# A change to a kernel

A Trainium2 kernel in raw Bass. Each change is traced through the code before it is run; then its result is given, and at the end why.

## The kernel

This version passes the check below.

~~~python
from contextlib import ExitStack
import concourse.bass as bass
from concourse import mybir
ALU = mybir.AluOpType
ACT = mybir.ActivationFunctionType
AX_X = mybir.AxisListType.X
F32 = mybir.dt.float32
F32R = mybir.dt.float32r
F16 = mybir.dt.float16
BF16 = mybir.dt.bfloat16
U32 = mybir.dt.uint32
P = 128
TB = 4
RAW_SLOTS = 6
WT_SLOTS = 14
TP_BANKS = 3
ATT_SLOTS = 3
LEAD = 3
EPS = 1e-5
MASKED = -1e30
def plan_blocks(n_ctx, n_kv, n_q):
    blocks = [("ctx", i) for i in range(n_ctx)]
    blocks += [("k", i) for i in range(n_kv)] + [("v", i) for i in range(n_kv)]
    blocks += [("q", 0), ("q", 1)]
    for g in range(2, n_q):
        blocks += [("q", g), ("dense", g - 2)]
    return blocks + [("dense", n_q - 2), ("dense", n_q - 1)]
def perceiver_layer_kernel(nc: bass.Bass, x, ctx_in, w_qkv, w_dense, w_gate, w_up, w_down, out):
    _, S, D = x.shape
    SK = ctx_in.shape[1]
    HD = w_dense.shape[1]
    M = w_gate.shape[0]
    DH = 128
    KVD = (w_qkv.shape[0] - HD) // 2
    KVH = KVD // DH
    G = HD // KVD
    BW = TB * P
    assert S == P and D == BW and G == TB and SK % BW == 0 and M % (4 * 64) == 0
    SCALE = float(DH) ** -0.5
    NCTX, NKV, NQ = SK // BW, KVD // BW, HD // BW
    BLOCKS = plan_blocks(NCTX, NKV, NQ)
    NB = len(BLOCKS)
    NU = NB * TB
    last_unit = {k: b * TB + TB - 1 for b, k in enumerate(BLOCKS)}
    PC_IN = D // 4 // 64
    PC_DN = M // 4 // 64
    JG, JD = M // 32, D // 32
    NF = -(-PC_DN // 2)
    with ExitStack() as ctx:
        def sb(name, shape, dt=F32):
            return ctx.enter_context(nc.sbuf_tensor(name, shape, dt))
        def sem(name):
            return ctx.enter_context(nc.semaphore(name))
        raw = sb("raw", [P, RAW_SLOTS, TB, BW])
        wt_hi = sb("wt_hi", [P, WT_SLOTS, BW], F32R)
        wt_lo = sb("wt_lo", [P, WT_SLOTS, BW], F32R)
        ffn_wt = sb("ffn_wt", [P, 3, M * 2])
        x_sb = sb("x_sb", [P, D])
        x1_sb = sb("x1_sb", [P, D])
        xn_sb = sb("xn_sb", [P, D])
        xT_hi = sb("xT_hi", [P, TB, P], F32R)
        xT_lo = sb("xT_lo", [P, TB, P], F32R)
        kT_hi = sb("kT_hi", [P, KVH, P], F32R)
        kT_lo = sb("kT_lo", [P, KVH, P], F32R)
        v_hi = sb("v_hi", [P, KVH, P], F32R)
        v_lo = sb("v_lo", [P, KVH, P], F32R)
        qk_sb = sb("qk_sb", [P, BW])
        qT_hi = sb("qT_hi", [P, G * P], F32R)
        qT_lo = sb("qT_lo", [P, G * P], F32R)
        p_sb = sb("p_sb", [P, G, P])
        pn_sb = sb("pn_sb", [P, G, P])
        pT_hi = sb("pT_hi", [P, G * P], F32R)
        pT_lo = sb("pT_lo", [P, G * P], F32R)
        aT_hi = sb("aT_hi", [P, ATT_SLOTS, G, P], F32R)
        aT_lo = sb("aT_lo", [P, ATT_SLOTS, G, P], F32R)
        ident = sb("ident", [P, P])
        ident_b = sb("ident_b", [P, P], BF16)
        mask = sb("mask", [P, G, P], BF16)
        stats = sb("stats", [P, 3, 6])
        mv = sb("mv", [P, 3, 2])
        rstd = sb("rstd", [P, 3])
        var_eps = sb("var_eps", [P, 3])
        minus_half = sb("minus_half", [P, 1])
        x_max = sb("x_max", [P, NCTX])
        x_negmax = sb("x_negmax", [P, 2])
        x_sum = sb("x_sum", [P, NCTX])
        x_tot = sb("x_tot", [P, 2])
        s_max = sb("s_max", [P, NQ, G])
        s_negmax = sb("s_negmax", [P, NQ, G])
        s_sum = sb("s_sum", [P, NQ, G])
        s_inv = sb("s_inv", [P, NQ, G])
        flat = ffn_wt[:].rearrange("p a b -> p (a b)")
        xp_sb = flat[:, 0:SK].rearrange("p (b n) -> p b n", b=NCTX)
        xpT_sb = flat[:, SK:2 * SK].rearrange("p (b n) -> p b n", b=NCTX)
        GROW = M * 2
        area = raw[:].rearrange("p s t n -> p (s t n)")
        down_raw = area[:, 0:GROW]
        taken = [GROW]
        def carve(n, dt=F32):
            words = n if dt == F32 else n // 2
            v = area[:, taken[0]:taken[0] + words]
            taken[0] += words
            return v if dt == F32 else v.bitcast(dt)
        x2_sb = carve(D)
        x3T_hi = carve(TB * P, F16).rearrange("p (c t) -> p c t", c=TB)
        x3T_lo = carve(TB * P, F16).rearrange("p (c t) -> p c t", c=TB)
        silu_sb = [carve(BW) for _ in range(NF)]
        h_sb = [carve(BW) for _ in range(NF)]
        hT_rest = silu_sb
        hT_hi = [carve(BW, BF16) for _ in range(NF)]
        hT_mid = [carve(BW, BF16) for _ in range(NF)]
        hT_lo = [carve(BW, BF16) for _ in range(NF)]
        out_sb = carve(D)
        bank = [ctx.enter_context(nc.psum_tensor(f"bank{i}", [P, BW], F32)) for i in range(8)]
        tp = bank[0:TP_BANKS]
        x_scores = bank[3:3 + NCTX]
        x_out = bank[7]
        proj, scores, xpose, att_out, dense = bank[3:8]
        raw_landed = [sem(f"raw_landed{i}") for i in range(RAW_SLOTS)]
        x_landed = sem("x_landed")
        ffn_landed = [sem(f"ffn_landed{i}") for i in range(3)]
        out_stored = sem("out_stored")
        consts_ready = sem("consts_ready")
        unit_transposed = sem("unit_transposed")
        hi_ready = sem("hi_ready")
        lo_ready = sem("lo_ready")
        unit_used = sem("unit_used")
        var_ready = sem("var_ready")
        rstd_ready = sem("rstd_ready")
        norm_ready = sem("norm_ready")
        xpose_ready = sem("xpose_ready")
        xpose_hi_ready = sem("xpose_hi_ready")
        xpose_lo_ready = sem("xpose_lo_ready")
        x_negmax_ready = sem("x_negmax_ready")
        x_exp_ready = sem("x_exp_ready")
        x_pT_ready = sem("x_pT_ready")
        x_pT_copied = sem("x_pT_copied")
        x_pv_done = sem("x_pv_done")
        qk_copied = sem("qk_copied")
        v_hi_ready = sem("v_hi_ready")
        v_lo_ready = sem("v_lo_ready")
        scored = sem("scored")
        negmax_ready = sem("negmax_ready")
        exp_ready = sem("exp_ready")
        inv_ready = sem("inv_ready")
        probs_ready = sem("probs_ready")
        pT_ready = sem("pT_ready")
        pT_hi_ready = sem("pT_hi_ready")
        pT_lo_ready = sem("pT_lo_ready")
        att_ready = sem("att_ready")
        aT_hi_ready = sem("aT_hi_ready")
        aT_lo_ready = sem("aT_lo_ready")
        dve_done = sem("dve_done")
        ffn_wt_ready = [sem(f"ffn_wt_ready{i}") for i in range(3)]
        gate_ready = sem("gate_ready")
        up_ready = sem("up_ready")
        silu_ready = sem("silu_ready")
        h_ready = sem("h_ready")
        hT_ready = sem("hT_ready")
        hT_hi_ready = sem("hT_hi_ready")
        rest_ready = sem("rest_ready")
        hT_mid_ready = sem("hT_mid_ready")
        hT_lo_ready = sem("hT_lo_ready")
        down_done = sem("down_done")
        result_ready = sem("result_ready")
        def block_src(kind, i):
            if kind == "dense":
                return w_dense[:, i * BW:(i + 1) * BW].rearrange("(t p) n -> p t n", p=P)
            rows = {"ctx": ctx_in[0], "q": w_qkv[0:HD], "k": w_qkv[HD:HD + KVD], "v": w_qkv[HD + KVD:]}[kind]
            return rows[i * BW:(i + 1) * BW].rearrange("(t p) n -> p t n", p=P)
        ffn_raw = [ffn_wt[:, 1, :], ffn_wt[:, 2, :], down_raw]
        ffn_dram = [w_gate, w_up, w_down]
        ffn_pc = [PC_IN, PC_IN, PC_DN]
        ffn_j = [JG, JG, JD]
        ffn_step_j = [512 // (32 * pc) for pc in ffn_pc]
        ffn_ops = [j // s for j, s in zip(ffn_j, ffn_step_j)]
        def ffn_view(w, part):
            return ffn_wt[:, w, :].bitcast(F16).rearrange("p (c n h) -> p c n h", c=ffn_pc[w], h=2)[part]
        PROJ = [k for k in BLOCKS if k[0] in "kvq"]
        QK = [k for k in PROJ if k[0] != "v"]
        COPY, XPOSE, SCORE, PROBS, VALUES = 1, 2, 4, 7, 9
        X_AHEAD = NCTX * TB + LEAD + 2
        KV_AHEAD = RAW_SLOTS * TB
        PV_AHEAD = KV_AHEAD + TP_BANKS
        STEPS = range(NCTX * TB, NU)
        N_LN = 2
        def ended(step, lag):
            return [k for k in PROJ if last_unit[k] + lag == step]
        ffn_at = {}
        for n in range(ffn_ops[0]):
            ffn_at[TB * 10 + 3 * n] = (0, n)
        for n in range(ffn_ops[1]):
            ffn_at[TB * 15 + 2 + 3 * n] = (1, n)
        GATE_AT, UP_AT = 12, 15
        groups = [min(2, PC_DN - 2 * f) for f in range(NF)]
        gate_bank = [bank[i] for i in (0, 2, 4, 0)]
        up_bank = [bank[i] for i in (1, 3, 6, 1)]
        hT_bank = [bank[i] for i in (5, 2, 5, 2)]
        block = ctx.enter_context(nc.Block())
        @block.sync
        def _(sp):
            sp.dma_start(x_sb[:], x[0]).then_inc(x_landed, 16)
            def load_ffn(w):
                pc = ffn_pc[w]
                dst = ffn_raw[w].bitcast(F16).rearrange("p (j d) -> p j d", j=ffn_j[w])
                for i in range(4):
                    src = ffn_dram[w][:, i * pc * 64:(i + 1) * pc * 64].rearrange("(j b) d -> b j d", b=32)
                    sp.dma_start(dst[32 * i:32 * i + 32], src).then_inc(ffn_landed[w], 16)
            for b, (kind, i) in enumerate(BLOCKS):
                old = b - RAW_SLOTS
                if old >= 0 and BLOCKS[old][0] == "ctx":
                    sp.wait_ge(x_pv_done, old + 1)
                elif old >= 0:
                    sp.wait_ge(unit_transposed, TB * (old + 1))
                if b == GATE_AT:
                    sp.wait_ge(x_pv_done, NCTX)
                    load_ffn(0)
                if b == UP_AT:
                    load_ffn(1)
                sp.dma_start(raw[:, b % RAW_SLOTS], block_src(kind, i)).then_inc(raw_landed[b % RAW_SLOTS], 16)
            sp.wait_ge(unit_transposed, TB * (NB - RAW_SLOTS + 2))
            load_ffn(2)
            sp.wait_ge(result_ready, 1)
            sp.dma_start(out[0], out_sb).then_inc(out_stored, 16)
            sp.wait_ge(out_stored, 16)
        CONSTS = 7
        @block.gpsimd
        def _(pool):
            def inverse_root(k):
                pool.wait_ge(var_ready, k + 1)
                nc.gpsimd.tensor_tensor(rstd[:, k:k + 1], var_eps[:, k:k + 1], minus_half[:],
                                        ALU.pow).then_inc(rstd_ready, 1)
            nc.gpsimd.memset(minus_half[:], -0.5).then_inc(consts_ready, 1)
            nc.gpsimd.memset(ident[:], 0.0).then_inc(consts_ready, 1)
            nc.gpsimd.memset(ident_b[:], 0.0).then_inc(consts_ready, 1)
            nc.gpsimd.memset(mask[:], 0.0).then_inc(consts_ready, 1)
            pool.wait_ge(consts_ready, 4)
            for m in (ident, ident_b):
                nc.gpsimd.affine_select(out=m[:], in_=m[:], compare_op=ALU.not_equal, fill=1.0, base=0,
                                        pattern=[[-1, P]], channel_multiplier=1).then_inc(consts_ready, 1)
            nc.gpsimd.affine_select(out=mask[:], in_=mask[:], compare_op=ALU.is_ge, fill=MASKED, base=0,
                                    pattern=[[0, G], [-1, P]], channel_multiplier=1).then_inc(consts_ready, 1)
            inverse_root(0)
            inverse_root(1)
            for g in range(NQ):
                pool.wait_ge(inv_ready, g + 1)
                if g >= 1:
                    pool.wait_ge(pT_ready, g)
                nc.gpsimd.tensor_tensor(pn_sb[:], p_sb[:], s_inv[:, g, :].unsqueeze(2).to_broadcast([P, G, P]),
                                        ALU.mult).then_inc(probs_ready, 1)
            inverse_root(2)
        @block.tensor
        def _(pe):
            done = [0]
            def transposes_to(n):
                for u in range(done[0], min(n, NU)):
                    b, c = divmod(u, TB)
                    if c == 0:
                        pe.wait_ge(raw_landed[b % RAW_SLOTS], 16 * (b // RAW_SLOTS + 1))
                    if u >= TP_BANKS:
                        pe.wait_ge(lo_ready, u - TP_BANKS + 1)
                    for t in range(TB):
                        last = nc.tensor.transpose(tp[u % TP_BANKS][:, t * P:(t + 1) * P],
                                                   raw[:, b % RAW_SLOTS, t, c * P:(c + 1) * P], ident[:])
                    last.then_inc(unit_transposed, 1)
                done[0] = max(done[0], min(n, NU))
            def transpose4(dst, tile_of, signal):
                for t in range(TB):
                    last = nc.tensor.transpose(dst[:, t * P:(t + 1) * P], tile_of(t), ident[:])
                last.then_inc(signal, 1)
            def product(u):
                b, c = divmod(u, TB)
                kind, i = BLOCKS[b]
                first, final = c == 0, c == TB - 1
                if kind == "dense":
                    hi, lo, dst = aT_hi[:, i % ATT_SLOTS, c, :], aT_lo[:, i % ATT_SLOTS, c, :], dense
                    first, final = first and i == 0, final and i == NQ - 1
                    if c == 0:
                        pe.wait_ge(aT_lo_ready, i + 1)
                elif kind == "ctx":
                    hi, lo, dst = xT_hi[:, c, :], xT_lo[:, c, :], x_scores[i]
                    if u == 0:
                        pe.wait_ge(xpose_lo_ready, 1)
                else:
                    hi, lo, dst = xT_hi[:, c, :], xT_lo[:, c, :], proj
                    n = PROJ.index((kind, i))
                    if c == 0 and n == 0:
                        pe.wait_ge(xpose_lo_ready, 2)
                    elif c == 0 and PROJ[n - 1][0] == "v":
                        pe.wait_ge(v_lo_ready, PROJ[n - 1][1] + 1)
                    elif c == 0:
                        pe.wait_ge(qk_copied, QK.index(PROJ[n - 1]) + 1)
                pe.wait_ge(lo_ready, u + 1)
                w_hi, w_lo = wt_hi[:, u % WT_SLOTS, :], wt_lo[:, u % WT_SLOTS, :]
                nc.tensor.matmul(dst[:], hi, w_hi, start=first, stop=False)
                nc.tensor.matmul(dst[:], hi, w_lo, start=False, stop=False)
                nc.tensor.matmul(dst[:], lo, w_hi, start=False, stop=final).then_inc(unit_used, 1)
            pe.wait_ge(consts_ready, CONSTS)
            transposes_to(1)
            pe.wait_ge(norm_ready, 1)
            transpose4(bank[7], lambda t: xn_sb[:, t * P:(t + 1) * P], xpose_ready)
            for u in range(NCTX * TB):
                transposes_to(u + LEAD + 1)
                product(u)
            transposes_to(X_AHEAD)
            for b in range(NCTX):
                pe.wait_ge(x_exp_ready, b + 1)
                transpose4(x_scores[b], lambda t: xp_sb[:, b, t * P:(t + 1) * P], x_pT_ready)
            for b in range(NCTX):
                pe.wait_ge(x_pT_copied, b + 1)
                for t in range(TB):
                    mm = nc.tensor.matmul(x_out[:], xpT_sb[:, b, t * P:(t + 1) * P], raw[:, b % RAW_SLOTS, t, :],
                                          start=(b == 0 and t == 0), stop=(b == NCTX - 1 and t == TB - 1))
                mm.then_inc(x_pv_done, 1)
                if b == 0:
                    transposes_to(KV_AHEAD)
            transposes_to(PV_AHEAD)
            pe.wait_ge(norm_ready, 2)
            transpose4(xpose, lambda t: xn_sb[:, t * P:(t + 1) * P], xpose_ready)
            def transpose_qk(j):
                pe.wait_ge(qk_copied, j + 1)
                pe.wait_ge(xpose_lo_ready, N_LN + j)
                transpose4(xpose, lambda t: qk_sb[:, t * P:(t + 1) * P], xpose_ready)
            def score(g):
                pe.wait_ge(xpose_lo_ready, N_LN + NKV + g + 1)
                if g >= 1:
                    pe.wait_ge(pT_lo_ready, g)
                nc.tensor.matmul(scores[:], ident_b[:], mask[:].rearrange("p g t -> p (g t)"),
                                 start=True, stop=False)
                for h in range(G):
                    s = slice(h * P, (h + 1) * P)
                    nc.tensor.matmul(scores[:, s], qT_hi[:, s], kT_hi[:, g, :], start=False, stop=False)
                    nc.tensor.matmul(scores[:, s], qT_hi[:, s], kT_lo[:, g, :], start=False, stop=False)
                    mm = nc.tensor.matmul(scores[:, s], qT_lo[:, s], kT_hi[:, g, :], start=False,
                                          stop=(h == G - 1))
                mm.then_inc(scored, 1)
            def transpose_probs(g):
                pe.wait_ge(probs_ready, g + 1)
                transpose4(scores, lambda t: pn_sb[:, t, :], pT_ready)
            def values(g):
                pe.wait_ge(pT_lo_ready, g + 1)
                if g == 0:
                    pe.wait_ge(v_lo_ready, NKV)
                else:
                    pe.wait_ge(aT_lo_ready, g)
                nc.tensor.matmul(att_out[:], v_hi[:, g, :], pT_hi[:], start=True, stop=False)
                nc.tensor.matmul(att_out[:], v_hi[:, g, :], pT_lo[:], start=False, stop=False)
                nc.tensor.matmul(att_out[:], v_lo[:, g, :], pT_hi[:], start=False, stop=True).then_inc(att_ready, 1)
            for step in STEPS:
                transposes_to(step + LEAD + 1)
                for kind, i in ended(step, XPOSE):
                    if kind != "v":
                        transpose_qk(QK.index((kind, i)))
                for kind, i in ended(step, SCORE):
                    if kind == "q":
                        score(i)
                for kind, i in ended(step, PROBS):
                    if kind == "q":
                        transpose_probs(i)
                for kind, i in ended(step, VALUES):
                    if kind == "q":
                        values(i)
                product(step)
            pe.wait_ge(norm_ready, 3)
            transpose4(xpose, lambda t: xn_sb[:, t * P:(t + 1) * P], xpose_ready)
            def gate_up(f):
                n = 64 * groups[f]
                if f == 0:
                    pe.wait_ge(xpose_lo_ready, N_LN + len(QK) + 1)
                    for w in range(2):
                        pe.wait_ge(ffn_wt_ready[w], ffn_ops[w])
                if f == NF - 1:
                    pe.wait_ge(h_ready, 1)
                for w, dst, signal in ((0, gate_bank[f], gate_ready), (1, up_bank[f], up_ready)):
                    view = ffn_wt[:, w, :].bitcast(F16).rearrange("p (c i m h) -> p c i m h", c=PC_IN, i=4, h=2)
                    for c in range(TB):
                        mv_w = view[:, c // 2, :, 128 * f:128 * f + n, c % 2]
                        o = dst[:, 0:4 * n].rearrange("p (i m) -> p i m", i=4)
                        nc.tensor.matmul(o, x3T_hi[:, c, :], mv_w, start=(c == 0), stop=False)
                        mm = nc.tensor.matmul(o, x3T_lo[:, c, :], mv_w, start=False, stop=(c == TB - 1))
                    mm.then_inc(signal, 1)
            def transpose_h(f):
                pe.wait_ge(h_ready, f + 1)
                if f >= 2:
                    pe.wait_ge(rest_ready, f - 1)
                for t in range(2 * groups[f]):
                    last = nc.tensor.transpose(hT_bank[f][:, t * P:(t + 1) * P], h_sb[f][:, t * P:(t + 1) * P], ident[:])
                last.then_inc(hT_ready, 1)
            def down(f):
                if f == 0:
                    pe.wait_ge(ffn_wt_ready[2], ffn_ops[2])
                pe.wait_ge(hT_lo_ready, f + 1)
                view = ffn_wt[:, 2, :].bitcast(F16).rearrange("p (c n h) -> p c h n", c=PC_DN, h=2)
                for t in range(2 * groups[f]):
                    w = view[:, 2 * f + t // 2, t % 2, :]
                    for k, part in enumerate((hT_hi, hT_mid, hT_lo)):
                        mm = nc.tensor.matmul(x_out[:], part[f][:, t * P:(t + 1) * P], w,
                                              start=(f == 0 and t == 0 and k == 0),
                                              stop=(f == NF - 1 and t == 2 * groups[f] - 1 and k == 2))
                if f == NF - 1:
                    mm.then_inc(down_done, 1)
            for f in range(NF + 2):
                if f < NF:
                    gate_up(f)
                if 1 <= f <= NF:
                    transpose_h(f - 1)
                if f >= 2:
                    down(f - 2)
        @block.scalar
        def _(act):
            done = [0]
            def highs_to(n):
                for u in range(done[0], min(n, NU)):
                    act.wait_ge(unit_transposed, u + 1)
                    if u >= WT_SLOTS:
                        act.wait_ge(unit_used, u - WT_SLOTS + 1)
                    nc.scalar.activation(wt_hi[:, u % WT_SLOTS, :], tp[u % TP_BANKS][:], ACT.Copy).then_inc(hi_ready, 1)
                done[0] = max(done[0], min(n, NU))
            highs_to(1)
            act.wait_ge(xpose_ready, 1)
            nc.scalar.activation(xT_hi[:].rearrange("p c t -> p (c t)"), bank[7][:], ACT.Copy).then_inc(xpose_hi_ready, 1)
            for u in range(NCTX * TB):
                highs_to(u + LEAD + 1)
            highs_to(X_AHEAD)
            act.wait_ge(x_negmax_ready, 1)
            for b in range(NCTX):
                nc.scalar.activation(xp_sb[:, b, :], x_scores[b][:], ACT.Exp, bias=x_negmax[:, 0:1],
                                     accum_out=x_sum[:, b:b + 1]).then_inc(x_exp_ready, 1)
            highs_to(PV_AHEAD)
            act.wait_ge(xpose_ready, 2)
            nc.scalar.activation(xT_hi[:].rearrange("p c t -> p (c t)"), xpose[:], ACT.Copy).then_inc(xpose_hi_ready, 1)
            for step in STEPS:
                highs_to(step + LEAD + 1)
                for kind, i in ended(step, COPY):
                    act.wait_ge(unit_used, last_unit[kind, i] + 1)
                    if kind == "v":
                        nc.scalar.activation(v_hi[:, TB * i:TB * i + TB, :].rearrange("p h e -> p (h e)"), proj[:],
                                             ACT.Copy).then_inc(v_hi_ready, 1)
                    else:
                        j = QK.index((kind, i))
                        act.wait_ge(xpose_ready, N_LN + j)
                        nc.scalar.activation(qk_sb[:], proj[:], ACT.Copy).then_inc(qk_copied, 1)
                for kind, i in ended(step, XPOSE):
                    if kind == "v":
                        continue
                    act.wait_ge(xpose_ready, N_LN + QK.index((kind, i)) + 1)
                    if kind == "k":
                        hi = kT_hi[:, TB * i:TB * i + TB, :].rearrange("p h t -> p (h t)")
                    else:
                        hi = qT_hi[:]
                        if i >= 1:
                            act.wait_ge(scored, i)
                    nc.scalar.activation(hi, xpose[:], ACT.Copy).then_inc(xpose_hi_ready, 1)
                for kind, i in ended(step, SCORE):
                    if kind != "q":
                        continue
                    act.wait_ge(negmax_ready, i + 1)
                    if i >= 1:
                        act.wait_ge(probs_ready, i)
                    for h in range(G):
                        nc.scalar.activation(p_sb[:, h, :], scores[:, h * P:(h + 1) * P], ACT.Exp,
                                             bias=s_negmax[:, i, h:h + 1], scale=SCALE,
                                             accum_out=s_sum[:, i, h:h + 1]).then_inc(exp_ready, 1)
                for kind, i in ended(step, PROBS):
                    if kind != "q":
                        continue
                    act.wait_ge(pT_ready, i + 1)
                    if i >= 1:
                        act.wait_ge(att_ready, i)
                    nc.scalar.activation(pT_hi[:], scores[:], ACT.Copy).then_inc(pT_hi_ready, 1)
                for kind, i in ended(step, VALUES):
                    if kind != "q":
                        continue
                    act.wait_ge(att_ready, i + 1)
                    if i >= ATT_SLOTS:
                        act.wait_ge(unit_used, last_unit["dense", i - ATT_SLOTS] + 1)
                    nc.scalar.activation(aT_hi[:, i % ATT_SLOTS].rearrange("p h t -> p (h t)"), att_out[:],
                                         ACT.Copy).then_inc(aT_hi_ready, 1)
            act.wait_ge(xpose_ready, N_LN + len(QK) + 1)
            act.wait_ge(unit_transposed, NU)
            nc.scalar.activation(x3T_hi.rearrange("p c t -> p (c t)"), xpose[:], ACT.Copy).then_inc(xpose_hi_ready, 1)
            for f in range(NF + 1):
                if f < NF:
                    n = 256 * groups[f]
                    act.wait_ge(gate_ready, f + 1)
                    nc.scalar.activation(silu_sb[f][:, 0:n], gate_bank[f][:, 0:n], ACT.Silu).then_inc(silu_ready, 1)
                if f >= 1:
                    n = 256 * groups[f - 1]
                    act.wait_ge(hT_ready, f)
                    nc.scalar.activation(hT_hi[f - 1][:, 0:n], hT_bank[f - 1][:, 0:n], ACT.Copy).then_inc(hT_hi_ready, 1)
                    act.wait_ge(rest_ready, f)
                    nc.scalar.activation(hT_mid[f - 1][:, 0:n], hT_rest[f - 1][:, 0:n], ACT.Copy)\
                        .then_inc(hT_mid_ready, 1)
        @block.vector
        def _(dve):
            chain = [0]
            def link(ins):
                chain[0] += 1
                ins.then_inc(dve_done, 1)
                dve.wait_ge(dve_done, chain[0])
            done = [0]
            def lows_to(n):
                for u in range(done[0], min(n, NU)):
                    dve.wait_ge(hi_ready, u + 1)
                    nc.vector.tensor_tensor(wt_lo[:, u % WT_SLOTS, :], tp[u % TP_BANKS][:],
                                            wt_hi[:, u % WT_SLOTS, :].bitcast(F32), ALU.subtract).then_inc(lo_ready, 1)
                done[0] = max(done[0], min(n, NU))
            def paired(v, c):
                return v.rearrange("p (i c a h) -> p c h i a", i=4, c=c, h=2)
            def chunked(v, c):
                return v.rearrange("p (c h i a) -> p c h i a", c=c, h=2, i=4)
            def norm(k, src):
                link(nc.vector.bn_stats(stats[:, k, :], src))
                link(nc.vector.bn_aggr(mv[:, k, :], stats[:, k, :]))
                nc.vector.tensor_scalar(var_eps[:, k:k + 1], mv[:, k, 1:2], EPS, None, ALU.add).then_inc(var_ready, 1)
                dve.wait_ge(rstd_ready, k + 1)
                parts = [(xn_sb[:], src)]
                if k == 2:
                    parts = [(chunked(xn_sb[:], PC_IN)[:, c], paired(src, PC_IN)[:, c]) for c in range(PC_IN)]
                for dst, part in parts:
                    last = nc.vector.tensor_scalar(dst, part, mv[:, k, 0:1], rstd[:, k:k + 1], ALU.subtract, ALU.mult)
                last.then_inc(norm_ready, 1)
            def ffn_transpose(w, n):
                if n == 0:
                    dve.wait_ge(ffn_landed[w], 64)
                    if w >= 1:
                        dve.wait_ge(ffn_wt_ready[w - 1], ffn_ops[w - 1])
                j0, j1 = n * ffn_step_j[w], (n + 1) * ffn_step_j[w]
                pc = ffn_pc[w]
                src = ffn_raw[w].bitcast(U32)[:, j0 * pc * 32:j1 * pc * 32]
                dst = ffn_wt[:, w, :].bitcast(U32).rearrange("p (c j b) -> p j c b", c=pc, b=32)[:, j0:j1]
                nc.vector.transpose(dst, src.rearrange("p (j c a) -> p j c a", c=pc, a=32)).then_inc(ffn_wt_ready[w], 1)
            dve.wait_ge(x_landed, 16)
            norm(0, x_sb[:])
            lows_to(1)
            dve.wait_ge(xpose_hi_ready, 1)
            nc.vector.tensor_tensor(xT_lo[:].rearrange("p c t -> p (c t)"), bank[7][:],
                                    xT_hi[:].rearrange("p c t -> p (c t)").bitcast(F32),
                                    ALU.subtract).then_inc(xpose_lo_ready, 1)
            for u in range(NCTX * TB):
                lows_to(u + LEAD + 1)
                if u % TB == TB - 1:
                    b = u // TB
                    dve.wait_ge(unit_used, u + 1)
                    nc.vector.tensor_reduce(x_max[:, b:b + 1], x_scores[b][:], AX_X, ALU.max).then_inc(dve_done, 1)
                    chain[0] += 1
            dve.wait_ge(dve_done, chain[0])
            link(nc.vector.tensor_reduce(x_negmax[:, 1:2], x_max[:], AX_X, ALU.max))
            nc.vector.tensor_scalar(x_negmax[:, 0:1], x_negmax[:, 1:2], -1.0, None, ALU.mult).then_inc(x_negmax_ready, 1)
            lows_to(X_AHEAD)
            for b in range(NCTX):
                dve.wait_ge(x_pT_ready, b + 1)
                nc.vector.tensor_copy(xpT_sb[:, b, :], x_scores[b][:]).then_inc(x_pT_copied, 1)
            link(nc.vector.tensor_reduce(x_tot[:, 0:1], x_sum[:], AX_X, ALU.add))
            link(nc.vector.reciprocal(x_tot[:, 1:2], x_tot[:, 0:1]))
            lows_to(KV_AHEAD)
            dve.wait_ge(x_pv_done, NCTX)
            link(nc.vector.scalar_tensor_tensor(out=x1_sb[:], in0=x_out[:], scalar=x_tot[:, 1:2], in1=x_sb[:],
                                                op0=ALU.mult, op1=ALU.add))
            norm(1, x1_sb[:])
            lows_to(PV_AHEAD)
            dve.wait_ge(xpose_hi_ready, 2)
            nc.vector.tensor_tensor(xT_lo[:].rearrange("p c t -> p (c t)"), xpose[:],
                                    xT_hi[:].rearrange("p c t -> p (c t)").bitcast(F32),
                                    ALU.subtract).then_inc(xpose_lo_ready, 1)
            for step in STEPS:
                lows_to(step + LEAD + 1)
                for kind, i in ended(step, COPY):
                    if kind == "v":
                        dve.wait_ge(v_hi_ready, i + 1)
                        s = slice(TB * i, TB * i + TB)
                        nc.vector.tensor_tensor(v_lo[:, s, :].rearrange("p h e -> p (h e)"), proj[:],
                                                v_hi[:, s, :].rearrange("p h e -> p (h e)").bitcast(F32),
                                                ALU.subtract).then_inc(v_lo_ready, 1)
                for kind, i in ended(step, XPOSE):
                    if kind == "v":
                        continue
                    dve.wait_ge(xpose_hi_ready, N_LN + QK.index((kind, i)) + 1)
                    if kind == "k":
                        s = slice(TB * i, TB * i + TB)
                        lo, hi = (v[:, s, :].rearrange("p h t -> p (h t)") for v in (kT_lo, kT_hi))
                    else:
                        lo, hi = qT_lo[:], qT_hi[:]
                    nc.vector.tensor_tensor(lo, xpose[:], hi.bitcast(F32), ALU.subtract).then_inc(xpose_lo_ready, 1)
                for kind, i in ended(step, SCORE):
                    if kind != "q":
                        continue
                    dve.wait_ge(scored, i + 1)
                    link(nc.vector.tensor_reduce(s_max[:, i, :], scores[:].rearrange("p (g t) -> p g t", g=G),
                                                 AX_X, ALU.max))
                    nc.vector.tensor_scalar(s_negmax[:, i, :], s_max[:, i, :], -SCALE, None,
                                            ALU.mult).then_inc(negmax_ready, 1)
                if step in ffn_at:
                    ffn_transpose(*ffn_at[step])
                for kind, i in ended(step, SCORE + 2):
                    if kind != "q":
                        continue
                    dve.wait_ge(exp_ready, G * (i + 1))
                    nc.vector.reciprocal(s_inv[:, i, :], s_sum[:, i, :]).then_inc(inv_ready, 1)
                for kind, i in ended(step, PROBS):
                    if kind != "q":
                        continue
                    dve.wait_ge(pT_hi_ready, i + 1)
                    nc.vector.tensor_tensor(pT_lo[:], scores[:], pT_hi[:].bitcast(F32), ALU.subtract)\
                        .then_inc(pT_lo_ready, 1)
                for kind, i in ended(step, VALUES):
                    if kind != "q":
                        continue
                    dve.wait_ge(aT_hi_ready, i + 1)
                    nc.vector.tensor_tensor(aT_lo[:, i % ATT_SLOTS].rearrange("p h t -> p (h t)"), att_out[:],
                                            aT_hi[:, i % ATT_SLOTS].rearrange("p h t -> p (h t)").bitcast(F32),
                                            ALU.subtract).then_inc(aT_lo_ready, 1)
            for n in range(ffn_ops[2]):
                ffn_transpose(2, n)
            dve.wait_ge(unit_used, NU)
            link(nc.vector.tensor_tensor(x2_sb, dense[:], x1_sb[:], ALU.add))
            norm(2, x2_sb)
            dve.wait_ge(xpose_hi_ready, N_LN + len(QK) + 1)
            nc.vector.tensor_tensor(x3T_lo.rearrange("p c t -> p (c t)"), xpose[:],
                                    x3T_hi.rearrange("p c t -> p (c t)"), ALU.subtract).then_inc(xpose_lo_ready, 1)
            for f in range(NF + 1):
                if f < NF:
                    n = 256 * groups[f]
                    dve.wait_ge(silu_ready, f + 1)
                    dve.wait_ge(up_ready, f + 1)
                    c = groups[f]
                    for k in range(c):
                        last = nc.vector.tensor_tensor(chunked(h_sb[f][:, 0:n], c)[:, k],
                                                       paired(up_bank[f][:, 0:n], c)[:, k],
                                                       paired(silu_sb[f][:, 0:n], c)[:, k], ALU.mult)
                    last.then_inc(h_ready, 1)
                if f >= 1:
                    n = 256 * groups[f - 1]
                    dve.wait_ge(hT_hi_ready, f)
                    nc.vector.tensor_tensor(hT_rest[f - 1][:, 0:n], hT_bank[f - 1][:, 0:n], hT_hi[f - 1][:, 0:n],
                                            ALU.subtract).then_inc(rest_ready, 1)
                    dve.wait_ge(hT_mid_ready, f)
                    nc.vector.tensor_tensor(hT_lo[f - 1][:, 0:n], hT_rest[f - 1][:, 0:n], hT_mid[f - 1][:, 0:n],
                                            ALU.subtract).then_inc(hT_lo_ready, 1)
            dve.wait_ge(down_done, 1)
            nc.vector.tensor_tensor(out_sb, x_out[:], x2_sb, ALU.add).then_inc(result_ready, 1)
_INS = ["x", "ctx_4096", "L0_attn_w_qkv", "L0_attn_w_dense", "L0_ffn_W_gate", "L0_ffn_W_up", "L0_ffn_W_down"]
def kernel(**inputs):
    import numpy as np
    import concourse.bacc as bacc
    from concourse.bass_utils import run_bass_kernel_spmd
    nc = bacc.Bacc("TRN2", target_bir_lowering=False, num_devices=1)
    arrays, args = {}, []
    for name in _INS:
        a = np.ascontiguousarray(inputs[name])
        arrays[f"in_{name}"] = a
        args.append(nc.dram_tensor(f"in_{name}", a.shape, mybir.dt.from_np(a.dtype), kind="ExternalInput").ap())
    out = nc.dram_tensor("out", inputs["x"].shape, F32, kind="ExternalOutput").ap()
    perceiver_layer_kernel(nc, *args, out)
    r = run_bass_kernel_spmd(nc, [arrays], core_ids=[0])
    return r.results[0]["out"]
~~~

## The check

Each version is built for the chip and then run in the instruction-level simulator with its race detector on. The run must end, and the outputs must be finite and agree with the reference within bounds. A version can fail by a data race, a semaphore race, a deadlock, NaN or inf, wrong values, a read of memory that it has not written, or a refusal by the build. The simulator fills memory that was never written with NaN and refuses most reads of bytes that still belong to an earlier tile. The race detector takes semaphore waits and drains, with what follows from them, as order. Queue order serves between TensorE's matmuls and transposes, except in the row-tile case below; on another engine it does not order a compute instruction's write after an earlier compute instruction's read, whatever the distance. It also counts as data races, when nothing orders them, two engines on one PSUM bank and 32-partition quadrant, reads included; two matmuls from different row tiles of one tiling mode into one bank and quadrant; and two Pool instructions in which different Q7 cores both read or both write the same 16 partitions, the cores being counted from each operand's start partition. A wait on an engine's compute instruction covers its earlier compute instructions. Most reads of SBUF or PSUM bytes last written under another tensor's name are refused, padding included.

## Change 1, to the kernel above

~~~diff
--- before.py
+++ after.py
@@ -12,19 +12,21 @@
 P = 128
 TB = 4
 RAW_SLOTS = 6
+EARLY_SLOTS = 3
+AHEAD = 4
 WT_SLOTS = 14
 TP_BANKS = 3
-ATT_SLOTS = 3
+ATT_SLOTS = 4
 LEAD = 3
 EPS = 1e-5
 MASKED = -1e30
 def plan_blocks(n_ctx, n_kv, n_q):
     blocks = [("ctx", i) for i in range(n_ctx)]
     blocks += [("k", i) for i in range(n_kv)] + [("v", i) for i in range(n_kv)]
-    blocks += [("q", 0), ("q", 1)]
-    for g in range(2, n_q):
-        blocks += [("q", g), ("dense", g - 2)]
-    return blocks + [("dense", n_q - 2), ("dense", n_q - 1)]
+    blocks += [("q", g) for g in range(AHEAD)]
+    for g in range(AHEAD, n_q):
+        blocks += [("dense", g - AHEAD), ("q", g)]
+    return blocks + [("dense", g) for g in range(n_q - AHEAD, n_q)]
 def perceiver_layer_kernel(nc: bass.Bass, x, ctx_in, w_qkv, w_dense, w_gate, w_up, w_down, out):
     _, S, D = x.shape
     SK = ctx_in.shape[1]
@@ -40,6 +42,7 @@
     NCTX, NKV, NQ = SK // BW, KVD // BW, HD // BW
     BLOCKS = plan_blocks(NCTX, NKV, NQ)
     NB = len(BLOCKS)
+    EARLY_BLOCKS = RAW_SLOTS + EARLY_SLOTS
     NU = NB * TB
     last_unit = {k: b * TB + TB - 1 for b, k in enumerate(BLOCKS)}
     PC_IN = D // 4 // 64
@@ -92,12 +95,25 @@
         flat = ffn_wt[:].rearrange("p a b -> p (a b)")
         xp_sb = flat[:, 0:SK].rearrange("p (b n) -> p b n", b=NCTX)
         xpT_sb = flat[:, SK:2 * SK].rearrange("p (b n) -> p b n", b=NCTX)
+        early = flat[:, 2 * SK:2 * SK + EARLY_SLOTS * TB * BW].rearrange("p (s t n) -> p s t n", s=EARLY_SLOTS, t=TB)
+        def raw_slot(b):
+            if b < EARLY_BLOCKS:
+                return b, (raw[:, b] if b < RAW_SLOTS else early[:, b - RAW_SLOTS]), None
+            s = (b - EARLY_BLOCKS) % RAW_SLOTS
+            return s, raw[:, s], (b - EARLY_BLOCKS if b < EARLY_BLOCKS + RAW_SLOTS else b - RAW_SLOTS)
+        def raw_count(b):
+            before = raw_slot(b)[2]
+            return (0 if b == 0 else 16) if before is None else 16 + raw_count(before)
         GROW = M * 2
         area = raw[:].rearrange("p s t n -> p (s t n)")
-        down_raw = area[:, 0:GROW]
-        taken = [GROW]
+        down_at = ((NB - 6 - EARLY_BLOCKS) % RAW_SLOTS) * TB * BW
+        down_raw = area[:, down_at:down_at + GROW]
+        taken = [0]
         def carve(n, dt=F32):
             words = n if dt == F32 else n // 2
+            if taken[0] == down_at:
+                taken[0] += GROW
+            assert taken[0] + words <= down_at or taken[0] >= down_at + GROW
             v = area[:, taken[0]:taken[0] + words]
             taken[0] += words
             return v if dt == F32 else v.bitcast(dt)
@@ -115,8 +131,11 @@
         tp = bank[0:TP_BANKS]
         x_scores = bank[3:3 + NCTX]
         x_out = bank[7]
-        proj, scores, xpose, att_out, dense = bank[3:8]
-        raw_landed = [sem(f"raw_landed{i}") for i in range(RAW_SLOTS)]
+        scores, xpose, att_out, dense = bank[4:8]
+        def proj_bank(n):
+            return dense if n % 2 and n < 2 * NKV + AHEAD else bank[3]
+        raw_landed = [sem(f"raw_landed{i}") for i in range(EARLY_BLOCKS)]
+        ctx0_landed = [sem(f"ctx0_landed{c}") for c in range(TB)]
         x_landed = sem("x_landed")
         ffn_landed = [sem(f"ffn_landed{i}") for i in range(3)]
         out_stored = sem("out_stored")
@@ -178,9 +197,9 @@
             return ffn_wt[:, w, :].bitcast(F16).rearrange("p (c n h) -> p c n h", c=ffn_pc[w], h=2)[part]
         PROJ = [k for k in BLOCKS if k[0] in "kvq"]
         QK = [k for k in PROJ if k[0] != "v"]
-        COPY, XPOSE, SCORE, PROBS, VALUES = 1, 2, 4, 7, 9
+        COPY, XPOSE, SCORE, INVERSE, PROBS, VALUES = 1, 2, 4, 6, 9, 11
         X_AHEAD = NCTX * TB + LEAD + 2
-        KV_AHEAD = RAW_SLOTS * TB
+        KV_AHEAD = (NCTX + NKV) * TB
         PV_AHEAD = KV_AHEAD + TP_BANKS
         STEPS = range(NCTX * TB, NU)
         N_LN = 2
@@ -188,10 +207,10 @@
             return [k for k in PROJ if last_unit[k] + lag == step]
         ffn_at = {}
         for n in range(ffn_ops[0]):
-            ffn_at[TB * 10 + 3 * n] = (0, n)
+            ffn_at[TB * 12 + 3 * n] = (0, n)
         for n in range(ffn_ops[1]):
-            ffn_at[TB * 15 + 2 + 3 * n] = (1, n)
-        GATE_AT, UP_AT = 12, 15
+            ffn_at[TB * 17 + 3 * n] = (1, n)
+        GATE_AT, UP_AT = 14, 17
         groups = [min(2, PC_DN - 2 * f) for f in range(NF)]
         gate_bank = [bank[i] for i in (0, 2, 4, 0)]
         up_bank = [bank[i] for i in (1, 3, 6, 1)]
@@ -207,19 +226,27 @@
                     src = ffn_dram[w][:, i * pc * 64:(i + 1) * pc * 64].rearrange("(j b) d -> b j d", b=32)
                     sp.dma_start(dst[32 * i:32 * i + 32], src).then_inc(ffn_landed[w], 16)
             for b, (kind, i) in enumerate(BLOCKS):
-                old = b - RAW_SLOTS
-                if old >= 0 and BLOCKS[old][0] == "ctx":
+                slot, dst, old = raw_slot(b)
+                if old is not None and BLOCKS[old][0] == "ctx":
                     sp.wait_ge(x_pv_done, old + 1)
-                elif old >= 0:
+                elif old is not None:
                     sp.wait_ge(unit_transposed, TB * (old + 1))
                 if b == GATE_AT:
                     sp.wait_ge(x_pv_done, NCTX)
+                    sp.wait_ge(unit_transposed, TB * EARLY_BLOCKS)
                     load_ffn(0)
                 if b == UP_AT:
                     load_ffn(1)
-                sp.dma_start(raw[:, b % RAW_SLOTS], block_src(kind, i)).then_inc(raw_landed[b % RAW_SLOTS], 16)
-            sp.wait_ge(unit_transposed, TB * (NB - RAW_SLOTS + 2))
-            load_ffn(2)
+                if b == NB - 2:
+                    sp.wait_ge(unit_transposed, TB * (NB - 4))
+                    load_ffn(2)
+                src = block_src(kind, i)
+                if b == 0:
+                    for c in range(TB):
+                        s = slice(c * P, (c + 1) * P)
+                        sp.dma_start(dst[:, :, s], src[:, :, s]).then_inc(ctx0_landed[c], 16)
+                else:
+                    sp.dma_start(dst, src).then_inc(raw_landed[slot], 16)
             sp.wait_ge(result_ready, 1)
             sp.dma_start(out[0], out_sb).then_inc(out_stored, 16)
             sp.wait_ge(out_stored, 16)
@@ -255,19 +282,28 @@
             def transposes_to(n):
                 for u in range(done[0], min(n, NU)):
                     b, c = divmod(u, TB)
-                    if c == 0:
-                        pe.wait_ge(raw_landed[b % RAW_SLOTS], 16 * (b // RAW_SLOTS + 1))
+                    slot, src, _ = raw_slot(b)
+                    if b == 0:
+                        pe.wait_ge(ctx0_landed[c], 16)
+                    elif c == 0:
+                        pe.wait_ge(raw_landed[slot], raw_count(b))
                     if u >= TP_BANKS:
                         pe.wait_ge(lo_ready, u - TP_BANKS + 1)
                     for t in range(TB):
                         last = nc.tensor.transpose(tp[u % TP_BANKS][:, t * P:(t + 1) * P],
-                                                   raw[:, b % RAW_SLOTS, t, c * P:(c + 1) * P], ident[:])
+                                                   src[:, t, c * P:(c + 1) * P], ident[:])
                     last.then_inc(unit_transposed, 1)
                 done[0] = max(done[0], min(n, NU))
             def transpose4(dst, tile_of, signal):
                 for t in range(TB):
                     last = nc.tensor.transpose(dst[:, t * P:(t + 1) * P], tile_of(t), ident[:])
                 last.then_inc(signal, 1)
+            def left(n):
+                kind, i = PROJ[n]
+                if kind == "v":
+                    pe.wait_ge(v_lo_ready, i + 1)
+                else:
+                    pe.wait_ge(qk_copied, QK.index(PROJ[n]) + 1)
             def product(u):
                 b, c = divmod(u, TB)
                 kind, i = BLOCKS[b]
@@ -277,19 +313,19 @@
                     first, final = first and i == 0, final and i == NQ - 1
                     if c == 0:
                         pe.wait_ge(aT_lo_ready, i + 1)
+                    if first:
+                        left(2 * NKV + AHEAD - 1)
                 elif kind == "ctx":
                     hi, lo, dst = xT_hi[:, c, :], xT_lo[:, c, :], x_scores[i]
                     if u == 0:
                         pe.wait_ge(xpose_lo_ready, 1)
                 else:
-                    hi, lo, dst = xT_hi[:, c, :], xT_lo[:, c, :], proj
                     n = PROJ.index((kind, i))
+                    hi, lo, dst = xT_hi[:, c, :], xT_lo[:, c, :], proj_bank(n)
                     if c == 0 and n == 0:
                         pe.wait_ge(xpose_lo_ready, 2)
-                    elif c == 0 and PROJ[n - 1][0] == "v":
-                        pe.wait_ge(v_lo_ready, PROJ[n - 1][1] + 1)
-                    elif c == 0:
-                        pe.wait_ge(qk_copied, QK.index(PROJ[n - 1]) + 1)
+                    elif c == 0 and n >= 2:
+                        left(n - 1 if proj_bank(n) is proj_bank(n - 1) else n - 2)
                 pe.wait_ge(lo_ready, u + 1)
                 w_hi, w_lo = wt_hi[:, u % WT_SLOTS, :], wt_lo[:, u % WT_SLOTS, :]
                 nc.tensor.matmul(dst[:], hi, w_hi, start=first, stop=False)
@@ -309,7 +345,7 @@
             for b in range(NCTX):
                 pe.wait_ge(x_pT_copied, b + 1)
                 for t in range(TB):
-                    mm = nc.tensor.matmul(x_out[:], xpT_sb[:, b, t * P:(t + 1) * P], raw[:, b % RAW_SLOTS, t, :],
+                    mm = nc.tensor.matmul(x_out[:], xpT_sb[:, b, t * P:(t + 1) * P], raw[:, b, t, :],
                                           start=(b == 0 and t == 0), stop=(b == NCTX - 1 and t == TB - 1))
                 mm.then_inc(x_pv_done, 1)
                 if b == 0:
@@ -433,13 +469,14 @@
                 highs_to(step + LEAD + 1)
                 for kind, i in ended(step, COPY):
                     act.wait_ge(unit_used, last_unit[kind, i] + 1)
+                    src = proj_bank(PROJ.index((kind, i)))
                     if kind == "v":
-                        nc.scalar.activation(v_hi[:, TB * i:TB * i + TB, :].rearrange("p h e -> p (h e)"), proj[:],
+                        nc.scalar.activation(v_hi[:, TB * i:TB * i + TB, :].rearrange("p h e -> p (h e)"), src[:],
                                              ACT.Copy).then_inc(v_hi_ready, 1)
                     else:
                         j = QK.index((kind, i))
                         act.wait_ge(xpose_ready, N_LN + j)
-                        nc.scalar.activation(qk_sb[:], proj[:], ACT.Copy).then_inc(qk_copied, 1)
+                        nc.scalar.activation(qk_sb[:], src[:], ACT.Copy).then_inc(qk_copied, 1)
                 for kind, i in ended(step, XPOSE):
                     if kind == "v":
                         continue
@@ -569,7 +606,8 @@
                     if kind == "v":
                         dve.wait_ge(v_hi_ready, i + 1)
                         s = slice(TB * i, TB * i + TB)
-                        nc.vector.tensor_tensor(v_lo[:, s, :].rearrange("p h e -> p (h e)"), proj[:],
+                        nc.vector.tensor_tensor(v_lo[:, s, :].rearrange("p h e -> p (h e)"),
+                                                proj_bank(PROJ.index((kind, i)))[:],
                                                 v_hi[:, s, :].rearrange("p h e -> p (h e)").bitcast(F32),
                                                 ALU.subtract).then_inc(v_lo_ready, 1)
                 for kind, i in ended(step, XPOSE):
@@ -592,7 +630,7 @@
                                             ALU.mult).then_inc(negmax_ready, 1)
                 if step in ffn_at:
                     ffn_transpose(*ffn_at[step])
-                for kind, i in ended(step, SCORE + 2):
+                for kind, i in ended(step, INVERSE):
                     if kind != "q":
                         continue
                     dve.wait_ge(exp_ready, G * (i + 1))
~~~

### Trace

1. The diff, hunk by hunk.
   - Constants: `EARLY_SLOTS`, `AHEAD` are new; `ATT_SLOTS` goes 3 to 4 (`aT_hi`, `aT_lo`).
   - `plan_blocks`: four q blocks first, then dense and q alternating.
   - `EARLY_BLOCKS`, `early`, `raw_slot`, `raw_count`: three more raw slots inside `ffn_wt`.
   - `down_raw` moves to `down_at`; `carve` steps over it.
   - `proj_bank`: projections use bank 3 or `dense` (bank 7). `raw_landed` has nine entries; `ctx0_landed` is new.
   - Lags: `INVERSE` = 6 is named, `PROBS` 7 to 9, `VALUES` 9 to 11. `KV_AHEAD` is reworded.
   - `ffn_at`, `GATE_AT`, `UP_AT` move later.
   - SP loop: new waits, down load before block NB-2, block 0 in four DMAs.
   - PE: landing waits, `left`, bank waits in `product`, `raw[:, b, t, :]`.
   - ACT and DVE read `proj_bank(...)`; DVE uses `INVERSE`.

2. Sizes. The inputs' shapes are not printed, but the passing code limits them. `G == TB` gives HD = 4*KVD, so NQ = 4*NKV. The `x_scores` banks allow at most NCTX = 4. The old `PV_AHEAD` of 27 made unit 26 wait for `unit_used` 13 before STEPS, so NCTX = 4. The old up transposes started at step 62, so NKV = 1 (NU = 56) is excluded. NKV = 2, NQ = 8, NB = 24, NU = 96 is consistent. Four FFN bank entries give NF = 4, and M = 1792 makes 3584 + 8704 words fill `area` exactly (12288).

3. SBUF in bytes per partition. raw 49152, wt 57344, ffn_wt 43008, x/x1/xn 6144, xT 4096, kT and v 16384, qk 2048, qT 4096, p/pn 4096, pT 4096, aT now 16384, ident/ident_b/mask 1792, small ones 684. The sum is 209324, against 212992 for 208 KiB as the Trainium skill's SBUF page puts the usable space. It fits, by more than 3,000 bytes.

4. Block order: ctx 0-3, k0 4, k1 5, v0 6, v1 7, q0 8, q1 9, q2 10, q3 11, d0 12, q4 13, d1 14, q5 15, d2 16, q6 17, d3 18, q7 19, d4-d7 20-23.

5. Does `raw_slot` clobber live data? Blocks 6-8 take `early`, words 4096 to 10240 of 10752, after `xpT_sb`. Block 9 takes slot 0 with old = 0 and waits `x_pv_done` 1; block 13 takes slot 4 with old = 4 and waits `unit_transposed` 20; block 15 takes slot 0 with old = 9. `raw_count(9)` = 16 + `raw_count(0)` = 16, right because block 0 uses `ctx0_landed`. `raw_count(10)` = 32, `raw_count(15)` = 32. All match the increments.

6. Can the gate load overwrite `early` while it is read? Gate raw is words 3584 to 7168, up raw 7168 to 10752. `sp.wait_ge(unit_transposed, TB * EARLY_BLOCKS)` is 36, so all of blocks 0-8 are transposed, and `x_pv_done` 4 frees `xpT_sb`. The up load follows on SP at b = 17, past that same wait. Closed.

7. Down load. `down_at` = (9 % 6) * 2048 = 6144, so `down_raw` covers 6144 to 9728: slot 3 and part of slot 4. Their last blocks are 18 and 19, and `unit_transposed` 80 covers unit 79. Blocks 22 and 23 land in slots 1 and 2. `carve` reaches exactly 6144 after `hT_hi`, jumps to 9728 and ends at 12288. The assert holds.

8. Projection banks. n = 0..7 alternates 3, 7; from n = 8 it is bank 3. k1 writes bank 7, formerly `x_out`: PE has waited `norm_ready` 2, which follows DVE's linked read of `x_out`. n = 2 calls `left(0)`, n = 3 `left(1)`, n = 8 `left(6)`, n = 9 `left(8)`. The first dense product calls `left(7)`, so q3 has left bank 7. No conflict.

9. FFN steps. Gate transposes run at steps 48 to 66, up at 68 to 86, all below 96 and distinct. The gate load needs only 36 transposed units, which PE issues by step 32. No cycle from there.

10. Now the lags against the new order. Last units: q0 35, q1 39, q2 43, q3 47, q4 55, q5 63, q6 71, q7 79. VALUES at +11 gives 46, 50, 54, 58, 66, 74, 82, 90. Dense blocks start at units 48, 56, 64, 72, 80, 84, 88, 92, each after its values step. The last VALUES step, 90, is inside STEPS. So `aT_lo_ready` is served in time, if the earlier stages run.

11. Do the stages of neighbouring heads stay in order on the `scores` bank? q0: SCORE at 35 + 4 = 39, PROBS at 35 + 9 = 44. q1: SCORE at 39 + 4 = 43. So PE meets `score(1)` at step 43, one step before `transpose_probs(0)` at step 44.

12. What does `score(1)` wait for? The unchanged lines are `if g >= 1:` and `pe.wait_ge(pT_lo_ready, g)`, so it needs `pT_lo_ready` 1. The only increment is DVE's `.then_inc(pT_lo_ready, 1)` in the PROBS stage, behind `dve.wait_ge(pT_hi_ready, i + 1)`. ACT raises `pT_hi_ready` only after `act.wait_ge(pT_ready, i + 1)`. `pT_ready` is raised only by `transpose4(scores, lambda t: pn_sb[:, t, :], pT_ready)` inside `transpose_probs(0)`.

13. Can PE reach `transpose_probs(0)` first? It is one instruction stream and blocks at a wait. In step 43 it runs `transposes_to(47)`, no XPOSE (43 - 2 = 41 ends no block), then `score(1)`. `transpose_probs(0)` lies in the next step of the same stream, so PE waits on an event that only its own later instruction can begin.

14. Does the old order confirm the reading? With `PROBS` 7, q0's PROBS was at 42 and q1's SCORE at 43, so `transpose_probs(0)` was issued first. The new lag of 9 exceeds `TB + SCORE` = 8, while q0 and q1 are four units apart. This holds whatever NKV is, because q0 and q1 are adjacent in any case.

15. Is PE stopped earlier by something else? `score(0)` at step 39 needs `xpose_lo_ready` 5, meaning two norms, k0, k1 and q0. q0's transpose is at PE step 37, and ACT and DVE serve it in their own step 37. Products 40 to 42 (block 10, q2, n = 6) wait `qk_copied` 3, which is q0's copy at ACT step 36. At SCORE, ACT's exp for q0 waits `negmax_ready` 1 from DVE step 39. All are reachable, so the first stop is step 43.

16. Weighing. Memory, banks, counts and space of the new slots close. The cycle in steps 11 to 13 is certain on every schedule: PE at `score(1)` waits for `pT_lo_ready` 1 and no other engine can supply it. No earlier race or build refusal was found. The forecast is a deadlock, with PE stuck in step 43, and ACT, DVE, Pool and SP stalling behind it.

Verdict before the run: it deadlocks (chance of passing: 2 in 100).

### Result

The version deadlocked.

~~~text
DeadlockException: Deadlock detected!
simulate(): machine quiescent with 52 timeline(s) still parked — deadlock:
  core 0 I-136: parked on SemWait { wait: SyncWait { sync_type: semaphore, id: 140, ant_name: Some("inv_ready"), wait_mode: sem_ge_imm, wait_value: Some(2), wait_reg: None }, receive_overhead_ns: 8 }
  core 0 I-1688: parked on SemWait { wait: SyncWait { sync_type: semaphore, id: 138, ant_name: Some("negmax_ready"), wait_mode: sem_ge_imm, wait_value: Some(2), wait_reg: None }, receive_overhead_ns: 4 }
  core 0 I-2143: parked on SemWait { wait: SyncWait { sync_type: semaphore, id: 137, ant_name: Some("scored"), wait_mode: sem_ge_imm, wait_value: Some(2), wait_reg: None }, receive_overhead_ns: 7 }
[cut]
~~~

## Trying a fix

Steps 11 to 13 found this. I-2143 is DVE at `scored` 2, I-1688 is ACT at `negmax_ready` 2, and I-136 is Pool at `inv_ready` 2: all await `score(1)`. PE's line is likely among those cut. `PROBS` must precede the next head's SCORE, four steps later: at most 7.

~~~diff
--- before.py
+++ after.py
@@ -198,5 +198,5 @@
         PROJ = [k for k in BLOCKS if k[0] in "kvq"]
         QK = [k for k in PROJ if k[0] != "v"]
-        COPY, XPOSE, SCORE, INVERSE, PROBS, VALUES = 1, 2, 4, 6, 9, 11
+        COPY, XPOSE, SCORE, INVERSE, PROBS, VALUES = 1, 2, 4, 6, 7, 11
         X_AHEAD = NCTX * TB + LEAD + 2
         KV_AHEAD = (NCTX + NKV) * TB
~~~

q0's probabilities are transposed at step 42, before `score(1)` at 43. The new risk is step 46: ACT's PROBS for q1 waits for `att_ready` 1, but PE issues `values(0)` in that step, needing only `pT_lo_ready` 1 and the V projections. `values(0)` still precedes dense unit 48, and step 90 stays inside `STEPS`. Slots and space totals are unchanged. A race hidden behind the deadlock in the raw slots or bank 7 remains possible. Chance of passing: 90 in 100.

The patched version passed the check.

The run confirms that `PROBS` = 7 cures the deadlock and that the raw slots, `proj_bank`, down load and `VALUES` = 11 pass with it in the simulator; the patched version was not run on a chip. It adds no wait. It gives up the longer `PROBS` lag, also for the later heads, which lie eight units apart. No run tested the change's other hunks alone. No printed place shows a second such slip.

## Why change 1 failed

One in-order stream cannot pass its own unmet wait, so `transpose_probs(g)` has to be issued before `score(g + 1)`. Since the step loop handles SCORE before PROBS, even a lag equal to `TB + SCORE` would fail. The rule comes from the code. Before the change, q0 and q1 were adjacent too, and `PROBS` = 7 protected them. The Trainium skill's page on debugging hangs lists unsatisfiable semaphore waits as a cause, so a chip would hang too (not run).

The trace in hindsight. The forecast of the trace was right, and steps 11 to 13 decided it. They hold, and recounting gives the same values, including 209324 bytes, `down_at` = 6144, and the lag 9 against `TB + SCORE` = 8.

Step 2 infers NKV = 2 and M = 1792 because the shapes are not printed; step 14 notes that the cycle does not depend on NKV. The result agrees with step 15: q0's score, maximum and inverse had been served.

The trace named no second fault. The patched version keeps the new slots, `proj_bank` and the moved down load, and its pass settles those doubts for the simulator only.

To carry over. When a change moves the lags of a software pipeline or makes blocks adjacent, compare, per in-order engine, the step of each wait for the previous item with the step that issues what feeds it, and within one step the order of the code: here, the `PROBS` lag against block spacing plus the `SCORE` lag.
